# A change to a kernel

A Trainium2 kernel in raw Bass for eight cores. Each change is traced through the code before it is run; then its result is given, and at the end why.

## The inputs

From the reference program:

~~~python
kernel_name = 'mk_prb_d1_jaxref_1024_55f674'
~~~

The reference program's inputs, by name, type and shape, before any split over the cores:

~~~text
L0_attn_inputs: float32 [4, 8192, 1024]
L0_attn_W1: float32 [1024, 2048]
L0_attn_b1: float32 [2048]
L0_attn_W2: float32 [1024, 1024]
L0_attn_b2: float32 [1024]
L0_attn_conv_shared_weight: float32 [16, 15]
L0_ffn_w1: float32 [4096, 1024]
L0_ffn_conv_w: float32 [4096, 1, 3]
L0_ffn_conv_b: float32 [4096]
L0_ffn_w2: float32 [1024, 4096]
~~~

## The kernel

This version passes the check below.

~~~python
import numpy as np
import ml_dtypes
from contextlib import ExitStack
import concourse.bass as bass
import concourse.mybir as mybir
from concourse.bass_utils import run_bass_kernel_spmd
F32 = mybir.dt.float32
BF16 = mybir.dt.bfloat16
FP8 = mybir.dt.float8e4
I32 = mybir.dt.int32
Alu = mybir.AluOpType
Act = mybir.ActivationFunctionType
AX = mybir.AxisListType
D = 1024
E2 = 2048
HID = 4096
KC = 8
NH = 16
NK = 15
CORE_T = 4096
PADL = 128
HALO = 128
IN_T = PADL + CORE_T + HALO
NT = 33
NO = 32
NX = 4
TW = 143
MAGIC = 12582912.0
RSQ = 1597463007.0
WIN = 256
NW = 16
HC = 32
STEPS = NW * HC
FW = 272
FP = 288
LAG = 14
C_MX, C_S2 = 6, 8
RND0 = 12
WIDE = 36
def f1_slot(k):
    return k % 4 if k < WIDE else k % 3
def f1_free(k):
    prev = [m for m in range(max(0, k - 7), k) if f1_slot(m) == f1_slot(k)]
    return prev[-1] + 1 if prev else 0
NU = 64
RING = 8
KEPT = 16
SUM_AT = 17
QU_FROM = 18
MU_ORDER = list(range(KEPT, NU)) + [0] + list(range(1, KEPT))
QU_LOADS = [0] + list(range(KEPT, NU))
N_LOADS = NU + len(QU_LOADS)
def load_unit(n):
    return MU_ORDER[n] if n < NU else QU_LOADS[n - NU]
def load_slot(n):
    if n < NU:
        u = MU_ORDER[n]
        if 1 <= u < KEPT:
            return u - 8 if u >= 12 else 8 + u
        return n % RING
    r = n - NU
    return r % 4 if r >= 33 else r % RING
def load_count(n):
    return sum(load_slot(m) == load_slot(n) for m in range(n + 1))
def qu_load(u):
    return MU_ORDER.index(u) if 1 <= u < KEPT else NU + QU_LOADS.index(u)
def loads_after(u):
    n0 = qu_load(u)
    later = [n for n in range(n0 + 1, N_LOADS) if load_slot(n) == load_slot(n0)]
    return later[:1]
def bg_units(p):
    if 4 <= p < SUM_AT - 1:
        i = sum(mu_step(t) for t in range(4, p))
        return [("mu", u) for u in range(i, min(NU, i + mu_step(p)))]
    if QU_FROM <= p < NT:
        i = sum(qu_step(t) for t in range(QU_FROM, p))
        return [("qu", u) for u in range(i, i + qu_step(p))]
    return []
def qu_step(p):
    return 5 if p in (21, 25, 29, 31) else 4
def mu_step(p):
    return {4: 4, 15: 5}.get(p, 5 + p % 2)
def build_nc():
    nc = bass.Bass("TRN2", target_bir_lowering=False)
    ap = lambda name, shape, dt, kind: nc.dram_tensor(name, shape, dt, kind=kind).ap()
    x_h = ap("xin", [IN_T, D], F32, "ExternalInput")
    W1_h = ap("W1", [D, E2], F32, "ExternalInput")
    b1_h = ap("b1g", [128, 514], F32, "ExternalInput")
    W2_h = ap("W2", [D, D], F32, "ExternalInput")
    b2b_h = ap("b2b", [128, D], F32, "ExternalInput")
    csw_h = ap("cswr", [128, NH * NK], F32, "ExternalInput")
    w1T_h = ap("fw1t", [D, HID], F32, "ExternalInput")
    cw_h = ap("fcw", [128, HC * 3], F32, "ExternalInput")
    cb_h = ap("fcb", [128, HC], F32, "ExternalInput")
    w2T_h = ap("fw2t", [HID, D], F32, "ExternalInput")
    idb_h = ap("identb", [128, 128], BF16, "ExternalInput")
    out_h = ap("out", [CORE_T, D], F32, "ExternalOutput")
    scr_n = ap("scr_n", [(NT + 1) * 128, D], BF16, "Internal")
    scr_r = ap("scr_r", [CORE_T, D], F32, "Internal")
    scr_T = ap("scr_T", [128 * NH * TW], BF16, "Internal")
    ctx = ExitStack()
    ps = lambda name, shape, dt: ctx.enter_context(nc.psum_tensor(name, shape, dt))
    sem = lambda name: ctx.enter_context(nc.semaphore(name))
    sbk = lambda c, name, shape, dt=F32: c.enter_context(nc.sbuf_tensor(name, shape, dt))
    sb = lambda name, shape, dt=F32: sbk(ctx, name, shape, dt)
    q1 = sb("q1", [128, KC * HID], FP8)
    q2 = sb("q2", [128, HC * D], FP8)
    idb = sb("idb", [128, 128], BF16)
    idf = sb("idf", [128, 128])
    cwc = sb("cw_c", [128, HC * 3])
    cbc = sb("cb_c", [128, HC])
    qsum = sb("qsum", [128, 2 * 64])
    qsc = sb("qsc", [128, 8])
    rsp = sb("rsp", [128, 6], BF16)
    rspt = sb("rspt", [128, 4])
    onesb = sb("onesb", [128, 128], BF16)
    nTw = sb("nTw", [128, 2 * KC * FP], BF16)
    ca = ExitStack()
    sa = lambda name, shape, dt=F32: sbk(ca, name, shape, dt)
    W1s = sa("W1s", [128, KC * E2], BF16)
    xn = sa("xn", [128, D])
    xnT = sa("xnT", [128, 2 * D], BF16)
    xnb = sa("xnb", [128, D], BF16)
    nbf = sa("nbf", [128, 3 * D], BF16)
    sg = sa("sg", [128, 2 * 512])
    stg = sa("stg", [128, 4 * D])
    W2s = sa("W2s", [128, KC * D], BF16)
    convT = sa("convT", [128, KC * WIN], BF16)
    xglu = sa("xglu", [128, 5 * D], BF16)
    Tz = sa("Tz", [128, NH * TW], BF16)
    b2b = sa("b2b_c", [128, D])
    xr = sa("xr", [128, NX * D])
    rt = sa("rt", [128, 2 * D])
    brow = sa("brow", [128, 512], BF16)
    lnc = sa("lnc", [128, 4 * 24])
    ca.close()
    cf = ExitStack()
    sf = lambda name, shape, dt=F32: sbk(cf, name, shape, dt)
    tapA = sf("tapA", [128, 4 * WIN])
    y4 = sf("y4", [128, 2 * 4 * WIN])
    ab4 = sf("ab4", [128, 2 * 4 * WIN])
    mx = sf("mx", [128, 4 * WIN])
    mf = sf("mf", [128, WIN])
    srow = sf("srow", [128, WIN])
    s2b = sf("s2b", [128, 2 * WIN])
    fcol = sf("fcol", [128, 16])
    h2a = sf("h2a", [128, HC * WIN])
    h2b = sf("h2b", [128, HC * WIN])
    n2T = sf("n2T", [128, 2 * HC * 128], BF16)
    qt = sf("qt", [128, 2 * D])
    ro = sf("ro", [128, 2 * D])
    cf.close()
    h2 = [h2a, h2b]
    bk = [ps(f"bk{i}", [128, 512], F32) for i in range(6)]
    bT = ps("bT", [128, 1024], BF16)
    bC = ps("bC", [128, 512], F32)
    bTf = bT[:].bitcast(F32)
    q1f = q1[:].bitcast(F32)
    q2f = q2[:].bitcast(F32)
    land = [q1f[:, i * D:(i + 1) * D] for i in range(8)] + [q2f[:, i * D:(i + 1) * D] for i in range(8)]
    fex = rt[:, 0:240]
    fmx = rt[:, 240:256]
    b1f = rt[:, 512:1024]
    b1m = rt[:, 1024:1026]
    b1h = rt[:, 1536:1792].bitcast(BF16)
    stgb = stg[:].bitcast(BF16)
    Zs = stgb[:, 0:NH * 143]
    zrow = stgb[:, 4 * D:5 * D]
    xT2 = convT[:, 0:D]
    f1bank = [bk[0], bk[1], bk[2], bk[3]]
    f2bank = [(bk[3], bk[4]), (bk[5], bTf)]
    d_c = sem("d_filter_in")
    d_id = sem("d_identity")
    d_b1 = sem("d_b1_in")
    d_cw = sem("d_cw_consts")
    d_z = sem("d_zeros")
    d_t1 = sem("d_filter_stored")
    d_t2 = sem("d_toeplitz")
    d_w1 = [[sem(f"d_W1_{s}_{i}") for i in range(KC)] for s in range(2)]
    d_w2 = [sem(f"d_W2_{i}") for i in range(KC)]
    d_x = [sem(f"d_x{i}") for i in range(NX)]
    d_r = [sem("d_r0"), sem("d_r1")]
    d_n = [sem("d_n0"), sem("d_n1"), sem("d_n2")]
    d_bg = [sem(f"d_stage{i}") for i in range(8 + 12)]
    d_nw = [sem("d_win0"), sem("d_win1")]
    d_rl = [sem("d_resid0"), sem("d_resid1")]
    d_xa = [sem("d_x_added0"), sem("d_x_added1")]
    d_o = [sem("d_out0"), sem("d_out1")]
    p_set = sem("p_memsets")
    p_rs = sem("p_rstd")
    p_ch = sem("p_chain")
    p_q = sem("p_h_scaled")
    a_exp = sem("a_exp")
    a_w1 = sem("a_W1_cast")
    p_xb = sem("p_xn_bf16")
    a_xT = sem("a_xnT")
    a_sg = [sem("a_gate0"), sem("a_gate1")]
    a_cT = sem("a_convT")
    a_abs = sem("a_abs_sum")
    a_t = sem("a_w_scaled")
    a_q = sem("a_w_ternary")
    a_A = sem("a_tap_mid")
    a_h = sem("a_silu")
    a_ab = sem("a_abs_h")
    a_s2 = sem("a_s2b")
    v_ch = sem("v_chain")
    v_fs = sem("v_filter_shifted")
    v_f = sem("v_filter")
    v_bp = sem("v_b1_parts")
    v_id = sem("v_identity_f32")
    v_w1 = sem("v_W1_cast")
    p_w1 = sem("p_W1_cast")
    p_w2 = sem("p_W2_cast")
    v_bn = sem("v_stats")
    v_xn = sem("v_xn")
    v_n = sem("v_n_bf16")
    v_gl = [sem("v_glu0"), sem("v_glu1")]
    v_r = sem("v_attn")
    v_cl = sem("v_w_clipped")
    v_sp = sem("v_scale_split")
    v_qs = sem("v_scales")
    v_B = sem("v_tap_left")
    v_Y = sem("v_taps")
    v_m = sem("v_running_max")
    v_fo = sem("v_max_folded")
    v_sr = sem("v_scale_rows")
    v_q = sem("v_h_rounded")
    v_o = sem("v_out")
    t_x = sem("t_xnT")
    t_w = [sem("t_W1_set0"), sem("t_W1_set1")]
    t_cv = sem("t_conv")
    t_o = sem("t_W2")
    t_sc = sem("t_scale_sum")
    t_f1 = sem("t_ffn1")
    t_mx = sem("t_maxT")
    t_s2 = sem("t_scaleT")
    t_f2 = sem("t_ffn2")
    def slot_buf(i):
        if i < 4:
            return stg[:, i * D:(i + 1) * D]
        return land[i + 8] if i < 8 else land[i - 8]
    xs = lambda p: xr[:, (p % NX) * D:(p % NX + 1) * D]
    xv = lambda t: t.rearrange("p (k c) -> p k c", k=KC)
    def xnT_of(p):
        return xT2 if p == 2 else xnT[:, (p % 2) * D:(p % 2 + 1) * D]
    def w1_banks(p, s):
        return (bk[2 * p], bk[2 * p + 1]) if p < 3 else (bk[2 * s], bk[2 * s + 1])
    def conv_use(p, u):
        return 4 * ((p - 3) // 2) + u + 1
    def is_conv(p):
        return p % 2 == 1 and 3 <= p <= 33
    def is_w2(p):
        return p % 2 == 0 and 4 <= p <= 34
    def sp_n(e, p):
        e.wait_ge(v_n, p + 1)
        e.dma_start(out=scr_n[128 * (p + 1):128 * (p + 2), :],
                    in_=nbf[:, (p % 3) * D:(p % 3 + 1) * D]).then_inc(d_n[p % 3], 16)
    def sp_r(e, t):
        e.wait_ge(v_r, 2 * t + 2)
        e.dma_start(out=scr_r[t * 128:(t + 1) * 128, :], in_=rt[:, (t % 2) * D:(t % 2 + 1) * D]).then_inc(d_r[t % 2], 16)
    def sp_x(e, p):
        if p >= NX:
            e.wait_ge(v_xn, p - NX + 1)
        e.dma_start(out=xs(p), in_=x_h[PADL + 128 * p:PADL + 128 * (p + 1), :]).then_inc(d_x[p % NX], 16)
    def w1_load(e, s, kc):
        e.dma_start(out=land[s * KC + kc].rearrange("p (h c) -> p h c", h=2),
                    in_=W1_h[kc * 128:(kc + 1) * 128, :].rearrange("p (h c) -> p h c", h=2)[:, :, s * 512:(s + 1) * 512]
                    ).then_inc(d_w1[s][kc], 16)
    def sp_win(e, w):
        if w >= 2:
            e.wait_ge(t_f1, HC * (w - 1))
        nw = nTw[:, (w % 2) * KC * FP:(w % 2 + 1) * KC * FP].rearrange("p (k c) -> p k c", k=KC)
        r0 = 128 + WIN * w - 1
        e.dma_start_transpose(out=nw[:, :, 0:FW], in_=scr_n[r0:r0 + FW, :]).then_inc(d_nw[w % 2], 16)
    def sp_resid(e, t):
        if t >= 2:
            e.wait_ge(d_o[t % 2], 16 * (t // 2))
        o = (t % 2) * D
        e.dma_start(out=ro[:, o:o + D], in_=scr_r[t * 128:(t + 1) * 128, :]).then_inc(d_rl[t % 2], 16)
    def sp_out(e, t):
        e.wait_ge(v_o, 2 * t + 2)
        e.dma_start(out=out_h[t * 128:(t + 1) * 128, :], in_=ro[:, (t % 2) * D:(t % 2 + 1) * D]).then_inc(d_o[t % 2], 16)
    def w2_load(e, kc):
        if kc % 2 == 0:
            e.wait_ge(v_w1, kc // 2 + 1)
        else:
            e.wait_ge(a_w1, kc // 2 + 1)
        e.dma_start(out=land[kc], in_=W2_h[kc * 128:(kc + 1) * 128, :]).then_inc(d_w2[kc], 16)
    def sp(e):
        sp_x(e, 0)
        sp_x(e, 1)
        w1_load(e, 0, 0)
        sp_x(e, 2)
        for kc in range(2, KC, 2):
            w1_load(e, 0, kc)
        for kc in range(KC - 2):
            w1_load(e, 1, kc)
        sp_x(e, 3)
        for kc in range(KC - 2, KC):
            w1_load(e, 1, kc)
        e.wait_ge(v_f, 1)
        e.dma_start(out=scr_T.rearrange("(t c) -> t c", t=128), in_=Zs).then_inc(d_t1, 16)
        sp_x(e, 4)
        e.wait_ge(p_set, 3)
        e.dma_start(out=scr_n[120:128, :], in_=zrow[0:8, :]).then_inc(d_z, 16)
        sp_n(e, 0)
        sp_n(e, 1)
        sp_x(e, 5)
        for kc in range(4):
            w2_load(e, kc)
        sp_n(e, 2)
        sp_x(e, 6)
        e.wait_ge(d_t1, 16)
        e.dma_start(out=Tz[:, 0:NH * TW - 1],
                    in_=scr_T[0:128 * (NH * TW - 1)].rearrange("(t c) -> t c", t=128)).then_inc(d_t2, 16)
        for kc in range(4, KC):
            w2_load(e, kc)
        sp_n(e, 3)
        sp_x(e, 7)
        for p in range(3, 33):
            if is_w2(p - 1):
                sp_r(e, p - 4)
            if p + 5 < NT:
                sp_x(e, p + 5)
            if p + 1 < NT:
                sp_n(e, p + 1)
            if is_w2(p):
                sp_r(e, p - 4)
            if p in (24, 28):
                e.wait_ge(d_z, 16)
                e.wait_ge(d_n[0], 16 * 2)
                e.wait_ge(d_n[1], 16 * 2)
                e.wait_ge(d_n[2], 16 * 2)
                sp_win(e, (p - 24) // 4)
        for i in range(3):
            e.wait_ge(d_n[i], 16 * 11)
        sp_r(e, 29)
        sp_r(e, 30)
        sp_r(e, 31)
        e.wait_ge(d_r[0], 16 * 16)
        e.wait_ge(d_r[1], 16 * 16)
        sp_resid(e, 0)
        sp_resid(e, 1)
        for t in range(NO):
            if t % 2 == 0 and t // 2 + 2 < NW:
                sp_win(e, t // 2 + 2)
            sp_out(e, t)
            if t + 2 < NO:
                sp_resid(e, t + 2)
        e.wait_ge(d_o[0], 16 * 16)
        e.wait_ge(d_o[1], 16 * 16)
    def pool_rstd(e, p):
        c = (p % 4) * 24
        v, y, t = lnc[:, c + 14:c + 15], lnc[:, c + 15:c + 16], lnc[:, c + 16:c + 17]
        yi = y.bitcast(I32)
        e.wait_ge(v_bn, p + 1)
        base = 10 * p
        e.tensor_scalar(yi, v.bitcast(I32), -0.5, RSQ, Alu.mult, Alu.add).then_inc(p_ch, 1)
        for it in range(3):
            e.wait_ge(p_ch, base + 3 * it + 1)
            e.tensor_scalar(t, y, y, v, Alu.mult, Alu.mult).then_inc(p_ch, 1)
            e.wait_ge(p_ch, base + 3 * it + 2)
            e.tensor_scalar(t, t, -0.5, 1.5, Alu.mult, Alu.add).then_inc(p_ch, 1)
            e.wait_ge(p_ch, base + 3 * it + 3)
            e.tensor_tensor(y, y, t, Alu.mult).then_inc(p_ch, 1)
        e.wait_ge(p_ch, base + 10)
        e.nop().then_inc(p_rs, 1)
    def pool_xb(e, p):
        e.wait_ge(v_xn, p + 1)
        if p:
            e.wait_ge(t_x, p)
        e.tensor_copy(xnb[:], xn[:]).then_inc(p_xb, 1)
    def pool_w1(e, kc):
        e.wait_ge(d_w1[1][kc], 16)
        e.tensor_copy(W1s[:, kc * E2:(kc + 1) * E2].rearrange("p (h c) -> p h c", h=2)[:, :, 512:1024],
                      land[KC + kc].rearrange("p (h c) -> p h c", h=2)).then_inc(p_w1, 1)
    def pool_w2(e, kc):
        e.wait_ge(d_w2[kc], 16)
        e.tensor_copy(W2s[:, kc * D:(kc + 1) * D], land[kc]).then_inc(p_w2, 1)
    def pool_xr(e, t):
        e.wait_ge(d_rl[t % 2], 16 * (t // 2 + 1))
        o = (t % 2) * D
        e.dma_start(out=ro[:, o:o + D], in_=x_h[PADL + t * 128:PADL + (t + 1) * 128, :],
                    accum_op=Alu.add).then_inc(d_xa[t % 2], 16)
    def pool(e):
        e.memset(onesb[:], 1.0).then_inc(p_set, 1)
        e.memset(Zs, 0.0).then_inc(p_set, 1)
        e.memset(zrow, 0.0).then_inc(p_set, 1)
        pool_rstd(e, 0)
        pool_xb(e, 0)
        pool_rstd(e, 1)
        pool_xb(e, 1)
        pool_rstd(e, 2)
        pool_xb(e, 2)
        pool_w1(e, 0)
        pool_w1(e, 2)
        pool_w1(e, 4)
        pool_w1(e, 6)
        pool_rstd(e, 3)
        pool_xb(e, 3)
        e.dma_start(out=b2b[:], in_=b2b_h[:]).then_inc(d_cw, 16)
        e.dma_start(out=cwc[:], in_=cw_h[:]).then_inc(d_cw, 16)
        e.dma_start(out=cbc[:], in_=cb_h[:]).then_inc(d_cw, 16)
        pool_rstd(e, 4)
        pool_xb(e, 4)
        pool_rstd(e, 5)
        for kc in range(4):
            pool_w2(e, kc)
        for p in range(3, NT):
            if p + 2 < NT and p < 5:
                pool_xb(e, p + 2)
            if p == 3:
                for kc in range(4, KC):
                    pool_w2(e, kc)
            if p + 3 < NT:
                pool_rstd(e, p + 3)
            if p + 2 < NT and p >= 5:
                pool_xb(e, p + 2)
        e.wait_ge(v_r, 64)
        e.wait_ge(d_r[0], 16 * 16)
        e.wait_ge(d_r[1], 16 * 16)
        for w in range(NW):
            e.wait_ge(a_s2, w + 1)
            for c in range(8):
                ch8 = 8 * w + c
                t, hq = c // 4, c % 4
                if ch8 >= 2:
                    e.wait_ge(v_q, ch8 - 1)
                hin = h2[w % 2][:, hq * 8 * WIN:(hq + 1) * 8 * WIN].rearrange("p (h c) -> p h c", h=8)
                sv = s2b[:, (w % 2) * WIN + t * 128:(w % 2) * WIN + (t + 1) * 128]
                e.tensor_tensor(qt[:, (ch8 % 2) * D:(ch8 % 2 + 1) * D].rearrange("p (h c) -> p h c", h=8),
                                hin[:, :, t * 128:(t + 1) * 128], sv[:, None, :].to_broadcast([128, 8, 128]),
                                Alu.mult).then_inc(p_q, 1)
                if hq == 2:
                    pool_xr(e, 2 * w + t)
    def pe_tx(e, p):
        e.wait_ge(p_xb, p + 1)
        if p:
            e.wait_ge(a_xT, p)
        for kc in range(KC):
            i = e.transpose(bT[:, kc * 128:(kc + 1) * 128], xnb[:, kc * 128:(kc + 1) * 128], idb[:])
        i.then_inc(t_x, 1)
    def w1_cast_wait(e, s, kc):
        if kc % 2 == 0:
            e.wait_ge(p_w1 if s else v_w1, kc // 2 + 1)
        else:
            e.wait_ge(a_w1, 4 * s + kc // 2 + 1)
    def pe_w1(e, p, s, ks):
        g, a = w1_banks(p, s)
        xT = xnT_of(p)
        for kc in ks:
            if kc == 0:
                e.wait_ge(a_xT, p + 1)
                if p >= 3:
                    e.wait_ge(v_gl[s], p)
                    e.wait_ge(v_gl[1], p - 2)
                elif s == 1:
                    e.wait_ge(v_gl[0], p + 1)
            if p == 0:
                w1_cast_wait(e, s, kc)
            lhs = xT[:, kc * 128:(kc + 1) * 128]
            w = W1s[:, kc * E2:(kc + 1) * E2]
            first = kc == 0 and (s == 0 or p < 3)
            end = p >= 3 and s == 1 and kc == KC - 1
            e.matmul(g[:, 0:512], lhs, w[:, D + 512 * s:D + 512 * s + 512], start=first, stop=end,
                     skip_group_check=True)
            i = e.matmul(a[:, 0:512], lhs, w[:, 512 * s:512 * s + 512], start=first, stop=end,
                         skip_group_check=True)
        if p >= 3 and s == 1 and ks[-1] == KC - 1:
            i.then_inc(t_w[1], 1)
    def pe_bias_half(e, p, s):
        if p == 0 and s == 0:
            e.wait_ge(v_bp, 1)
            e.wait_ge(p_set, 1)
        g, a = w1_banks(p, s)
        for b, q in ((g, 2 + s), (a, s)):
            i = e.matmul(b[:, 0:512], onesb[32 * q:32 * q + 32, :], brow[32 * q:32 * q + 32, :],
                         start=False, stop=True, skip_group_check=True)
        i.then_inc(t_w[s], 1)
    def pe_bias(e, p):
        e.wait_ge(v_gl[1], p)
        for b, q in ((0, 2), (1, 0), (2, 3), (3, 1)):
            i = e.matmul(bk[b][:, 0:512], onesb[32 * q:32 * q + 32, :], brow[32 * q:32 * q + 32, :],
                         start=(b >= 2), stop=(b < 2), skip_group_check=True)
        i.then_inc(t_w[0], 1)
    def pe_conv(e, p, u):
        G = (p - 3) // 2
        n = conv_use(p, u)
        if n > 1:
            e.wait_ge(a_cT, n - 1)
        e.wait_ge(v_gl[u // 2], min(2 * G + 3, NT))
        if n == 1:
            e.wait_ge(d_t2, 16)
        for cc in range(2):
            for j, (tau, lo, hi, o) in enumerate(((2 * G, 7, 142, 0), (2 * G + 1, 0, 135, 121),
                                                  (2 * G + 2, 0, 7, 249), (2 * G - 1, 135, 142, 0))):
                if tau < 0:
                    continue
                for hp in range(2):
                    h = 4 * u + 2 * cc + hp
                    i = e.matmul(bC[hp * 64:(hp + 1) * 64, cc * 256 + o:cc * 256 + o + hi - lo],
                                 xglu[:, (tau % 5) * D + h * 64:(tau % 5) * D + (h + 1) * 64],
                                 Tz[:, h * TW + lo:h * TW + hi],
                                 start=(cc == 0 and j == 0), stop=True, skip_group_check=True)
        i.then_inc(t_cv, 1)
    def pe_w2(e, t):
        G = t // 2
        e.wait_ge(a_cT, 4 * G + 4)
        if t:
            e.wait_ge(v_r, 2 * t)
        else:
            e.wait_ge(v_gl[1], 3)
        for j in range(KC):
            if t == 0:
                e.wait_ge(p_w2, j + 1)
            lhs = convT[:, j * WIN + (t % 2) * 128:j * WIN + (t % 2 + 1) * 128]
            e.matmul(bk[4][:, 0:512], lhs, W2s[:, j * D:j * D + 512], start=(j == 0), stop=(j == KC - 1))
            i = e.matmul(bk[5][:, 0:512], lhs, W2s[:, j * D + 512:(j + 1) * D], start=(j == 0), stop=(j == KC - 1))
        i.then_inc(t_o, 1)
    def pe_f1(e, k):
        w, hc = k // HC, k % HC
        bank = f1bank[f1_slot(k)]
        if hc == 0:
            e.wait_ge(d_nw[w % 2], 16 * (w // 2 + 1))
        if k == 0:
            e.wait_ge(a_q, NU // 2)
            e.wait_ge(v_gl[0], NT)
            e.wait_ge(a_sg[1], NT)
        if f1_free(k):
            e.wait_ge(v_Y, f1_free(k))
        for kc in range(KC):
            o = ((w % 2) * KC + kc) * FP
            i = e.matmul(bank[:, 0:258], q1[:, kc * HID + hc * 128:kc * HID + (hc + 1) * 128],
                         nTw[:, o:o + 258], start=(kc == 0), stop=(kc == KC - 1))
        i.then_inc(t_f1, 1)
    def pe_f2(e, v):
        t, u = v // 16, v % 16
        s = t % 2
        b0, b1 = f2bank[s]
        if u == 0 and t >= 2:
            e.wait_ge(v_o, 2 * (t - 1))
        if v == 0:
            e.wait_ge(a_q, NU)
            e.wait_ge(v_gl[1], NT)
            e.wait_ge(v_r, 64)
        if u % 4 == 0:
            e.wait_ge(v_q, 4 * t + u // 4 + 1)
        for hc in (2 * u, 2 * u + 1):
            lhs = n2T[:, (s * HC + hc) * 128:(s * HC + hc + 1) * 128]
            e.matmul(b0[:, 0:512], lhs, q2[:, hc * D:hc * D + 512],
                     start=(hc == 0), stop=(hc == HC - 1))
            i = e.matmul(b1[:, 0:512], lhs, q2[:, hc * D + 512:(hc + 1) * D],
                         start=(hc == 0), stop=(hc == HC - 1))
        i.then_inc(t_f2, 1)
    def pe(e):
        e.wait_ge(d_id, 16)
        pe_tx(e, 0)
        pe_w1(e, 0, 0, range(0, 5))
        pe_tx(e, 1)
        pe_w1(e, 0, 0, range(5, KC))
        pe_bias_half(e, 0, 0)
        pe_w1(e, 1, 0, range(0, 4))
        pe_tx(e, 2)
        pe_w1(e, 1, 0, range(4, KC))
        pe_bias_half(e, 1, 0)
        pe_w1(e, 2, 0, range(0, KC))
        pe_bias_half(e, 2, 0)
        pe_w1(e, 0, 1, range(0, KC))
        pe_bias_half(e, 0, 1)
        pe_w1(e, 1, 1, range(0, KC))
        pe_bias_half(e, 1, 1)
        pe_tx(e, 3)
        pe_w1(e, 2, 1, range(0, KC))
        pe_bias_half(e, 2, 1)
        for p in range(3, NT):
            nx = p + 1 < NT
            if p % 2 == 1 and p >= 5:
                pe_w2(e, p - 4)
            if nx:
                pe_tx(e, p + 1)
            if is_conv(p) and p != SUM_AT:
                pe_conv(e, p, 0)
            if p == SUM_AT:
                e.wait_ge(v_sp, 1)
                e.wait_ge(a_cT, 4 * ((SUM_AT - 3) // 2))
                for k3 in range(3):
                    i = e.matmul(bC[:, 0:2], onesb[:], rsp[:, 2 * k3:2 * k3 + 2], start=(k3 == 0), stop=(k3 == 2))
                i.then_inc(t_sc, 1)
            pe_w1(e, p, 0, range(0, KC))
            pe_bias(e, p)
            if p == SUM_AT:
                e.wait_ge(v_qs, 1)
                pe_conv(e, p, 0)
            if is_conv(p):
                pe_conv(e, p, 1)
            if is_w2(p):
                pe_w2(e, p - 4)
            pe_w1(e, p, 1, range(0, 4))
            if is_conv(p):
                pe_conv(e, p, 2)
            pe_w1(e, p, 1, range(4, KC))
            if is_conv(p):
                pe_conv(e, p, 3)
        pe_w2(e, 29)
        for u in range(4):
            pe_conv(e, 33, u)
            pe_f1(e, u)
        pe_w2(e, 30)
        pe_f1(e, 4)
        pe_f1(e, 5)
        pe_w2(e, 31)
        for k in range(STEPS + HC + LAG):
            w, j = k // HC - 1, k % HC
            if 0 <= w < NW and j == C_MX:
                if w == 0:
                    e.wait_ge(v_id, 1)
                e.wait_ge(v_fo, w + 1)
                if w:
                    e.wait_ge(a_s2, w)
                for t in range(2):
                    i = e.transpose(bC[:, t * 128:(t + 1) * 128], mf[:, t * 128:(t + 1) * 128], idf[:])
                i.then_inc(t_mx, 1)
            if 0 <= w < NW and j == C_S2:
                e.wait_ge(v_sr, w + 1)
                for t in range(2):
                    i = e.transpose(bC[:, 256 + t * 128:256 + (t + 1) * 128], srow[:, t * 128:(t + 1) * 128], idf[:])
                i.then_inc(t_s2, 1)
            if k % 2 == 0:
                if 6 <= k < STEPS:
                    pe_f1(e, k)
                    pe_f1(e, k + 1)
                v = k - HC - LAG
                if v >= 0:
                    pe_f2(e, v)
                    pe_f2(e, v + 1)
    def bg_load(e, n):
        u = load_unit(n)
        if u < 32:
            src = w1T_h[(u // 4) * 128:(u // 4 + 1) * 128, (u % 4) * D:(u % 4 + 1) * D]
        else:
            src = w2T_h[(u - 32) * 128:(u - 31) * 128, :]
        e.dma_start(out=slot_buf(load_slot(n)), in_=src).then_inc(d_bg[load_slot(n)], 16)
    def act_mu(e, n):
        buf = slot_buf(load_slot(n))
        e.wait_ge(d_bg[load_slot(n)], 16 * load_count(n))
        u = load_unit(n)
        out = buf
        if 1 <= u < KEPT:
            out = land[0]
            e.wait_ge(a_abs, n)
        e.activation(out, buf, Act.Abs, accum_out=qsum[:, u:u + 1]).then_inc(a_abs, 1)
        m = n + RING - 1
        if n == 0:
            e.wait_ge(p_w1, KC // 2)
            e.wait_ge(a_w1, KC)
            for m in range(4, RING):
                bg_load(e, m)
        else:
            e.wait_ge(a_abs, n)
            if m == NU - KEPT + 1:
                e.wait_ge(p_w2, KC)
            if m < NU + 4:
                bg_load(e, m)
    def act_bg(e, kind, u):
        if kind == "mu":
            act_mu(e, u)
            return
        n = qu_load(u)
        buf = slot_buf(load_slot(n))
        e.wait_ge(d_bg[load_slot(n)], 16 * load_count(n))
        if u == 0:
            e.wait_ge(v_qs, 1)
        e.activation(buf, buf, Act.Copy, bias=MAGIC, scale=qsc[:, 2 + u // 32:3 + u // 32]).then_inc(a_t, 1)
        if u:
            act_bg_fin(e, u - 1)
    def act_bg_fin(e, u):
        buf = slot_buf(load_slot(qu_load(u)))
        e.wait_ge(v_cl, u + 1)
        if u < 32:
            dst = q1[:, (u // 4) * HID + (u % 4) * D:(u // 4) * HID + (u % 4 + 1) * D]
        else:
            dst = q2[:, (u - 32) * D:(u - 31) * D]
        e.activation(dst, buf, Act.Copy, bias=-MAGIC, saturate=False).then_inc(a_q, 1)
        if u >= 1:
            for n in loads_after(u - 1):
                e.wait_ge(a_q, u)
                bg_load(e, n)
    def act_xT(e, p):
        e.wait_ge(t_x, p + 1)
        if p >= 3:
            e.wait_ge(t_w[1], p - 1)
        e.activation(xnT_of(p), bT[:], Act.Copy).then_inc(a_xT, 1)
    def act_sig(e, p, s):
        e.wait_ge(t_w[s], p + 1)
        if p:
            e.wait_ge(v_gl[s], p)
        e.activation(sg[:, s * 512:(s + 1) * 512], w1_banks(p, s)[0][:, 0:512], Act.Sigmoid).then_inc(a_sg[s], 1)
    def act_cv(e, p, u):
        n = conv_use(p, u)
        e.wait_ge(t_cv, n)
        if u == 0 and n > 1:
            e.wait_ge(t_o, 2 * ((p - 3) // 2))
        e.activation(convT[:, 2 * u * WIN:(2 * u + 2) * WIN], bC[:, 0:512], Act.Copy).then_inc(a_cT, 1)
    def act_A(e, k):
        hc = k % HC
        bank = f1bank[f1_slot(k)]
        e.wait_ge(t_f1, k + 1)
        if k >= 4:
            e.wait_ge(v_Y, k - 3)
        e.activation(tapA[:, (k % 4) * WIN:(k % 4 + 1) * WIN], bank[:, 1:1 + WIN], Act.Identity,
                     bias=cbc[:, hc:hc + 1], scale=cwc[:, hc * 3 + 1:hc * 3 + 2]).then_inc(a_A, 1)
    def act_silu(e, Q):
        w, q = Q // 8, Q % 8
        e.wait_ge(v_Y, 4 * Q + 4)
        if w >= 2 and q == 0:
            e.wait_ge(p_q, 8 * (w - 1))
        if Q == 8:
            e.wait_ge(d_r[0], 16 * 16)
            e.wait_ge(d_r[1], 16 * 16)
        e.activation(h2[w % 2][:, q * 1024:(q + 1) * 1024], y4[:, (Q % 2) * 1024:(Q % 2 + 1) * 1024],
                     Act.Silu).then_inc(a_h, 1)
    def act_abs(e, Q):
        w, q = Q // 8, Q % 8
        e.wait_ge(a_h, Q + 1)
        if Q >= 2:
            e.wait_ge(v_m, 7 * ((Q - 2) // 8) + max((Q - 2) % 8, 1))
        e.activation(ab4[:, (Q % 2) * 1024:(Q % 2 + 1) * 1024], h2[w % 2][:, q * 1024:(q + 1) * 1024],
                     Act.Abs).then_inc(a_ab, 1)
    def act_w1(e, s, ks):
        for kc in ks:
            e.wait_ge(d_w1[s][kc], 16)
            e.activation(W1s[:, kc * E2:(kc + 1) * E2].rearrange("p (h c) -> p h c", h=2)[:, :, s * 512:(s + 1) * 512],
                         land[s * KC + kc].rearrange("p (h c) -> p h c", h=2), Act.Copy).then_inc(a_w1, 1)
    def act(e):
        e.dma_start(out=idb[:], in_=idb_h[:]).then_inc(d_id, 16)
        e.dma_start(out=rt[:, 512:1026], in_=b1_h[:]).then_inc(d_b1, 16)
        e.dma_start(out=fex, in_=csw_h[:]).then_inc(d_c, 16)
        for kc in range(1, KC, 2):
            w1_load(e, 0, kc)
        e.wait_ge(v_fs, 1)
        e.activation(fex, fex, Act.Exp).then_inc(a_exp, 1)
        act_w1(e, 0, (1,))
        act_xT(e, 0)
        act_w1(e, 0, (3, 5))
        act_xT(e, 1)
        act_w1(e, 0, (7,))
        act_xT(e, 2)
        act_sig(e, 0, 0)
        act_sig(e, 1, 0)
        act_w1(e, 1, (1, 3))
        act_sig(e, 2, 0)
        act_w1(e, 1, (5, 7))
        act_sig(e, 0, 1)
        act_sig(e, 1, 1)
        act_xT(e, 3)
        e.wait_ge(d_t1, 16)
        e.wait_ge(d_z, 16)
        for n in range(4):
            bg_load(e, n)
        for p in range(3, 34):
            units = bg_units(p)
            conv = is_conv(p) and p < NT
            if 1 <= p <= NT:
                act_sig(e, p - 1, 1)
            if is_conv(p - 1):
                act_cv(e, p - 1, 3)
            if conv:
                for kind, u in units[0:1]:
                    act_bg(e, kind, u)
            if p + 1 < NT:
                act_xT(e, p + 1)
            if conv:
                act_cv(e, p, 0)
                for kind, u in units[1:2]:
                    act_bg(e, kind, u)
            elif p < NT:
                for kind, u in units[0:1]:
                    act_bg(e, kind, u)
                act_sig(e, p, 0)
                for kind, u in units[1:2]:
                    act_bg(e, kind, u)
            if p < NT and conv:
                act_sig(e, p, 0)
                act_cv(e, p, 1)
                act_cv(e, p, 2)
                for kind, u in units[2:]:
                    act_bg(e, kind, u)
            else:
                for kind, u in units[2:]:
                    act_bg(e, kind, u)
            if units and units[-1] == ("qu", NU - 1):
                act_bg_fin(e, NU - 1)
        e.wait_ge(t_w[1], NT)
        e.wait_ge(v_gl[1], NT)
        for i in range(3):
            e.wait_ge(d_n[i], 16 * 11)
        for u in range(4):
            act_cv(e, 33, u)
            act_A(e, u)
        for k in range(STEPS + HC + LAG):
            w, j = k // HC - 1, k % HC
            if 4 <= k < STEPS:
                act_A(e, k)
            if k >= 4 and k % 4 == 0 and k // 4 - 1 < STEPS // 4:
                act_silu(e, k // 4 - 1)
            if k >= 4 and k % 4 == 1 and k // 4 - 1 < STEPS // 4:
                act_abs(e, k // 4 - 1)
            if 0 <= w < NW and j == C_S2:
                e.wait_ge(t_s2, w + 1)
                if w >= 2:
                    e.wait_ge(p_q, 8 * (w - 1))
                e.activation(s2b[:, (w % 2) * WIN:(w % 2 + 1) * WIN], bC[:, 256:512], Act.Copy).then_inc(a_s2, 1)
    chain = [0]
    def ch(i):
        chain[0] += 1
        i.then_inc(v_ch, 1)
    def cw(e):
        e.wait_ge(v_ch, chain[0])
    def dve_filter_shift(e):
        f3 = fex.rearrange("p (a b) -> p a b", b=NK)
        m3 = fmx.rearrange("p (a b) -> p a b", b=1)
        e.wait_ge(d_c, 16)
        ch(e.reduce_max(m3, f3, AX.X))
        cw(e)
        e.tensor_sub(f3, f3, m3.to_broadcast([128, NH, NK])).then_inc(v_fs, 1)
    def dve_filter(e):
        f3 = fex.rearrange("p (a b) -> p a b", b=NK)
        m3 = fmx.rearrange("p (a b) -> p a b", b=1)
        e.wait_ge(a_exp, 1)
        ch(e.reduce_sum(m3, f3, AX.X))
        cw(e)
        ch(e.reciprocal(fmx, fmx))
        cw(e)
        e.wait_ge(p_set, 2)
        e.tensor_mul(Zs.rearrange("p (a b) -> p a b", b=143)[:, :, 0:NK], f3,
                     m3.to_broadcast([128, NH, NK])).then_inc(v_f, 1)
    def dve_b1_parts(e):
        e.wait_ge(d_b1, 16)
        ch(e.tensor_copy(b1h, b1f))
        cw(e)
        ch(e.scalar_tensor_tensor(b1f, b1h, b1m[:, 0:1], b1f, Alu.mult, Alu.add))
        cw(e)
        ch(e.tensor_copy(b1h, b1f))
        cw(e)
        ch(e.scalar_tensor_tensor(b1f, b1h, b1m[:, 1:2], b1f, Alu.mult, Alu.add))
        cw(e)
        e.tensor_copy(brow[:], b1f).then_inc(v_bp, 1)
    def dve_w1(e, s, ks):
        for kc in ks:
            e.wait_ge(d_w1[s][kc], 16)
            e.tensor_copy(W1s[:, kc * E2:(kc + 1) * E2].rearrange("p (h c) -> p h c", h=2)[:, :, s * 512:(s + 1) * 512],
                          land[s * KC + kc].rearrange("p (h c) -> p h c", h=2)).then_inc(v_w1, 1)
    def ln_a(e, p):
        c = (p % 4) * 24
        e.wait_ge(d_x[p % NX], 16 * (p // NX + 1))
        ch(e.bn_stats(lnc[:, c:c + 6], xs(p)[:, 0:512]))
        ch(e.bn_stats(lnc[:, c + 6:c + 12], xs(p)[:, 512:1024]))
        cw(e)
        ch(e.bn_aggr(lnc[:, c + 12:c + 14], lnc[:, c:c + 12]))
        cw(e)
        e.tensor_scalar_add(lnc[:, c + 14:c + 15], lnc[:, c + 13:c + 14], 1e-5).then_inc(v_bn, 1)
    def ln_b(e, p):
        c = (p % 4) * 24
        e.wait_ge(p_rs, p + 1)
        if p:
            e.wait_ge(v_n, p)
        e.tensor_scalar(xn[:], xs(p), lnc[:, c + 12:c + 13], lnc[:, c + 15:c + 16],
                        Alu.subtract, Alu.mult).then_inc(v_xn, 1)
    def ln_q(e, p):
        c = (p % 4) * 24
        e.wait_ge(v_xn, p + 1)
        ch(e.reduce_max(lnc[:, c + 17:c + 18], xn[:], AX.X, apply_absolute_value=True))
        cw(e)
        ch(e.tensor_scalar(lnc[:, c + 18:c + 19], lnc[:, c + 17:c + 18], 1e-5, 1.0 / 127.0, Alu.max, Alu.mult))
        cw(e)
        ch(e.reciprocal(lnc[:, c + 19:c + 20], lnc[:, c + 18:c + 19]))
        cw(e)
    def ln_c(e, p):
        c = (p % 4) * 24
        e.wait_ge(p_xb, p + 1)
        ch(e.tensor_scalar(xn[:], xn[:], lnc[:, c + 19:c + 20], MAGIC, Alu.mult, Alu.add))
        cw(e)
        if p >= 3:
            e.wait_ge(d_n[p % 3], 16 * (p // 3))
        e.tensor_scalar(nbf[:, (p % 3) * D:(p % 3 + 1) * D], xn[:], MAGIC, lnc[:, c + 18:c + 19], Alu.subtract, Alu.mult).then_inc(v_n, 1)
    def dve_glu(e, p, s):
        e.wait_ge(a_sg[s], p + 1)
        n = p - 5
        if n >= 0:
            G = (n - 1) // 2 + 1 if n % 2 else n // 2
            e.wait_ge(t_cv, min(4 * G + 2 * s + 2, 64))
        e.tensor_tensor(xglu[:, (p % 5) * D + 512 * s:(p % 5) * D + 512 * s + 512],
                        w1_banks(p, s)[1][:, 0:512], sg[:, s * 512:(s + 1) * 512], Alu.mult).then_inc(v_gl[s], 1)
    def dve_r(e, t):
        e.wait_ge(t_o, t + 1)
        if t == 0:
            e.wait_ge(d_cw, 48)
            e.wait_ge(v_f, 1)
        if t >= 2:
            e.wait_ge(d_r[t % 2], 16 * (t // 2))
        r = rt[:, (t % 2) * D:(t % 2 + 1) * D]
        e.tensor_add(r[:, 0:512], bk[4][:, 0:512], b2b[:, 0:512]).then_inc(v_r, 1)
        e.tensor_add(r[:, 512:1024], bk[5][:, 0:512], b2b[:, 512:1024]).then_inc(v_r, 1)
    def dve_clip(e, kind, u):
        if kind == "mu":
            return
        buf = slot_buf(load_slot(qu_load(u)))
        e.wait_ge(a_t, u + 1)
        e.tensor_scalar(buf, buf, MAGIC + 1.0, MAGIC - 1.0, Alu.min, Alu.max).then_inc(v_cl, 1)
    def dve_scales_split(e):
        e.wait_ge(a_abs, NU)
        S = qsc[:, 0:2]
        ch(e.reduce_sum(S.rearrange("p (a b) -> p a b", b=1),
                        qsum[:, 0:64].rearrange("p (a b) -> p a b", b=32), AX.X))
        cw(e)
        ch(e.tensor_copy(rsp[:, 0:2], S))
        cw(e)
        ch(e.tensor_copy(rspt[:, 0:2], rsp[:, 0:2]))
        cw(e)
        ch(e.tensor_sub(rspt[:, 2:4], S, rspt[:, 0:2]))
        cw(e)
        ch(e.tensor_copy(rsp[:, 2:4], rspt[:, 2:4]))
        cw(e)
        ch(e.tensor_copy(rspt[:, 0:2], rsp[:, 2:4]))
        cw(e)
        ch(e.tensor_sub(rspt[:, 2:4], rspt[:, 2:4], rspt[:, 0:2]))
        cw(e)
        e.tensor_copy(rsp[:, 4:6], rspt[:, 2:4]).then_inc(v_sp, 1)
    def dve_scales(e):
        e.wait_ge(t_sc, 1)
        ch(e.tensor_scalar(qsc[:, 0:2], bC[:, 0:2], 1.0 / (HID * D), 1e-5, Alu.mult, Alu.max))
        cw(e)
        ch(e.reciprocal(qsc[:, 2:4], qsc[:, 0:2]))
        e.wait_ge(d_cw, 48)
        ch(e.tensor_scalar_mul(cwc[:], cwc[:], qsc[:, 0:1]))
        cw(e)
        e.nop().then_inc(v_qs, 1)
    def tap_bufs(k):
        return (f1bank[f1_slot(k)], (k % HC) * 3, tapA[:, (k % 4) * WIN:(k % 4 + 1) * WIN],
                y4[:, (k % 8) * WIN:(k % 8 + 1) * WIN])
    def dve_tap_left(e, k):
        bank, c, A, Y = tap_bufs(k)
        e.wait_ge(a_A, k + 1)
        e.scalar_tensor_tensor(A, bank[:, 0:WIN], cwc[:, c:c + 1], A, Alu.mult, Alu.add).then_inc(v_B, 1)
    def dve_tap_right(e, k):
        bank, c, A, Y = tap_bufs(k)
        e.wait_ge(v_B, k + 1)
        if k >= 8 and k % 4 == 0:
            e.wait_ge(a_h, k // 4 - 1)
        e.scalar_tensor_tensor(Y, bank[:, 2:2 + WIN], cwc[:, c + 2:c + 3], A,
                               Alu.mult, Alu.add).then_inc(v_Y, 1)
    def dve_max(e, Q):
        w, q = Q // 8, Q % 8
        if q == 0:
            return
        e.wait_ge(a_ab, Q + 1)
        b0, b1 = ab4[:, 0:1024], ab4[:, 1024:2048]
        if q == 1:
            if w:
                e.wait_ge(v_fo, w)
            e.tensor_max(mx[:], b0, b1).then_inc(v_m, 1)
        else:
            e.wait_ge(v_m, 7 * w + q - 1)
            e.tensor_max(mx[:], mx[:], b1 if q % 2 else b0).then_inc(v_m, 1)
    def dve_fold(e, w):
        e.wait_ge(v_m, 7 * w + 7)
        ch(e.tensor_max(mx[:, 0:512], mx[:, 0:512], mx[:, 512:1024]))
        cw(e)
        if w:
            e.wait_ge(t_mx, w)
        e.tensor_max(mf[:], mx[:, 0:256], mx[:, 256:512]).then_inc(v_fo, 1)
    def dve_s2(e, w):
        e.wait_ge(t_mx, w + 1)
        o = (w % 2) * 8
        am, c2, s2, ec = (fcol[:, o + 2 * i:o + 2 * i + 2] for i in range(4))
        ch(e.reduce_max(am.rearrange("p (a b) -> p a b", b=1),
                        bC[:, 0:256].rearrange("p (a b) -> p a b", b=128), AX.X))
        cw(e)
        ch(e.tensor_scalar(c2, am, 1e-5, 1.0 / 127.0, Alu.max, Alu.mult))
        cw(e)
        ch(e.reciprocal(s2, c2))
        cw(e)
        if w:
            e.wait_ge(t_s2, w)
        e.tensor_copy(srow[:].rearrange("p (a b) -> p a b", b=128),
                      s2.rearrange("p (a b) -> p a b", b=1).to_broadcast([128, 2, 128])).then_inc(v_sr, 1)
        if w >= 2:
            e.wait_ge(v_o, 4 * (w - 1))
        ch(e.tensor_scalar_mul(ec, c2, qsc[:, 1:2]))
    def dve_round(e, c8):
        t, hq = c8 // 4, c8 % 4
        e.wait_ge(p_q, c8 + 1)
        if t >= 2:
            e.wait_ge(t_f2, 16 * (t - 2) + 4 * (hq + 1))
        o = ((t % 2) * HC + 8 * hq) * 128
        e.tensor_scalar(n2T[:, o:o + 1024], qt[:, (c8 % 2) * D:(c8 % 2 + 1) * D], MAGIC, MAGIC,
                        Alu.add, Alu.subtract).then_inc(v_q, 1)
    def dve_out(e, t):
        w = t // 2
        e.wait_ge(t_f2, 16 * (t + 1))
        e.wait_ge(d_xa[t % 2], 16 * (t // 2 + 1))
        if t % 2 == 0:
            cw(e)
        ec = fcol[:, (w % 2) * 8 + 6 + t % 2:(w % 2) * 8 + 7 + t % 2]
        r = ro[:, (t % 2) * D:(t % 2 + 1) * D]
        b = f2bank[t % 2]
        for i in range(2):
            rr = r[:, i * 512:(i + 1) * 512]
            e.scalar_tensor_tensor(rr, b[i][:, 0:512], ec, rr, Alu.mult, Alu.add).then_inc(v_o, 1)
    def dve(e):
        ln_a(e, 0)
        dve_b1_parts(e)
        dve_filter_shift(e)
        ln_b(e, 0)
        ln_a(e, 1)
        dve_w1(e, 0, (0,))
        ln_q(e, 0)
        dve_w1(e, 0, (2,))
        ln_a(e, 2)
        ln_c(e, 0)
        ln_b(e, 1)
        dve_w1(e, 0, (4,))
        ln_q(e, 1)
        dve_filter(e)
        ln_c(e, 1)
        dve_w1(e, 0, (6,))
        ln_b(e, 2)
        ln_q(e, 2)
        dve_glu(e, 0, 0)
        ln_c(e, 2)
        dve_glu(e, 1, 0)
        dve_glu(e, 2, 0)
        ln_a(e, 3)
        dve_glu(e, 0, 1)
        ln_b(e, 3)
        ln_q(e, 3)
        ln_c(e, 3)
        ln_a(e, 4)
        dve_glu(e, 1, 1)
        ln_b(e, 4)
        ln_q(e, 4)
        ln_c(e, 4)
        ln_a(e, 5)
        e.tensor_copy(idf[:], idb[:]).then_inc(v_id, 1)
        for p in range(3, NT + 1):
            units = bg_units(p)
            dve_glu(e, p - 1, 1)
            if p + 3 < NT and p >= 5:
                ln_a(e, p + 3)
            if p == SUM_AT:
                dve_scales(e)
            for kind, u in units[0:1]:
                dve_clip(e, kind, u)
            if p % 2 == 0:
                if p < NT:
                    dve_glu(e, p, 0)
                if p + 2 < NT:
                    ln_b(e, p + 2)
                    ln_q(e, p + 2)
                if is_w2(p):
                    dve_r(e, p - 4)
                for kind, u in units[1:2]:
                    dve_clip(e, kind, u)
            else:
                if p + 2 < NT:
                    ln_b(e, p + 2)
                    ln_q(e, p + 2)
                for kind, u in units[1:2]:
                    dve_clip(e, kind, u)
                if p < NT:
                    dve_glu(e, p, 0)
                if is_w2(p - 1):
                    dve_r(e, p - 4)
            if p + 2 < NT:
                ln_c(e, p + 2)
            if p < 5:
                ln_a(e, p + 3)
            for kind, u in units[2:]:
                dve_clip(e, kind, u)
            if p == SUM_AT - 1:
                dve_scales_split(e)
        for k in range(STEPS + HC + LAG + 4):
            if k < STEPS and k % 2 == 1:
                dve_tap_left(e, k - 1)
                dve_tap_left(e, k)
                dve_tap_right(e, k - 1)
                dve_tap_right(e, k)
            if k == 4:
                dve_r(e, 30)
            if k == 6:
                dve_r(e, 31)
            if k >= 6 and (k - 6) % 4 == 0 and (k - 6) // 4 < STEPS // 4:
                dve_max(e, (k - 6) // 4)
            w, j = k // HC - 1, k % HC
            if 0 <= w < NW and j == C_MX - 3:
                dve_fold(e, w)
            if 0 <= w < NW and j == C_MX - 1:
                dve_s2(e, w)
            c8 = k - HC - RND0
            if c8 >= 0 and c8 % 4 == 0 and c8 // 4 < 8 * NW:
                dve_round(e, c8 // 4)
            t = k - HC - LAG - 17
            if t >= 0 and t % 16 == 0 and t // 16 < NO:
                dve_out(e, t // 16)
    with nc.Block() as block:
        @block.sync
        def _(e):
            sp(e)
        @block.vector
        def _(e):
            dve(e)
        @block.scalar
        def _(e):
            act(e)
        @block.gpsimd
        def _(e):
            pool(e)
        @block.tensor
        def _(e):
            pe(e)
    ctx.close()
    return nc
def prep_inputs(L0_attn_inputs, L0_attn_W1, L0_attn_b1, L0_attn_W2, L0_attn_b2,
                L0_attn_conv_shared_weight, L0_ffn_w1, L0_ffn_conv_w, L0_ffn_conv_b,
                L0_ffn_w2):
    x = np.asarray(L0_attn_inputs, dtype=np.float32)
    W1 = np.ascontiguousarray(np.asarray(L0_attn_W1, np.float32))
    b1 = np.asarray(L0_attn_b1, np.float32)
    W2 = np.ascontiguousarray(np.asarray(L0_attn_W2, np.float32))
    b2 = np.asarray(L0_attn_b2, np.float32)
    csw = np.asarray(L0_attn_conv_shared_weight, np.float32)
    fw1 = np.ascontiguousarray(np.asarray(L0_ffn_w1, np.float32))
    fcw = np.asarray(L0_ffn_conv_w, np.float32)
    fcb = np.asarray(L0_ffn_conv_b, np.float32)
    fw2 = np.ascontiguousarray(np.asarray(L0_ffn_w2, np.float32))
    b1g = np.zeros((128, 514), np.float32)
    for q in range(4):
        b1g[32 * q:32 * q + 3, 0:512] = b1.reshape(4, 512)[q]
        b1g[32 * q + 1:32 * q + 3, 512] = -1.0
        b1g[32 * q + 2, 513] = -1.0
    b2b = np.ascontiguousarray(np.broadcast_to(b2[None, :], (128, D)))
    ident = np.eye(128, dtype=np.float32).astype(ml_dtypes.bfloat16)
    def csw_rep(flip):
        c = csw if flip else csw[:, ::-1]
        return np.ascontiguousarray(np.broadcast_to(c.reshape(1, NH * NK), (128, NH * NK)))
    def cw_rep(flip):
        c = fcw[:, 0, ::-1] if flip else fcw[:, 0, :]
        return np.ascontiguousarray(c.reshape(HC, 128, 3).transpose(1, 0, 2).reshape(128, HC * 3))
    cb_rs = np.ascontiguousarray(fcb.reshape(HC, 128).T)
    fw1t = np.ascontiguousarray(fw1.T)
    fw2t = np.ascontiguousarray(fw2.T)
    in_maps = []
    for c in range(8):
        b, h = c // 2, c % 2
        xb = x[b]
        if h == 1:
            xb = xb[::-1]
        xpad = np.zeros((IN_T, D), np.float32)
        xpad[PADL:PADL + CORE_T] = xb[0:CORE_T]
        xpad[PADL + CORE_T:] = xb[CORE_T:CORE_T + HALO]
        in_maps.append({
            "xin": np.ascontiguousarray(xpad),
            "W1": W1, "b1g": b1g, "W2": W2, "b2b": b2b,
            "cswr": csw_rep(h == 1),
            "fw1t": fw1t, "fcw": cw_rep(h == 1), "fcb": cb_rs, "fw2t": fw2t,
            "identb": ident,
        })
    return in_maps
def kernel(L0_attn_inputs, L0_attn_W1, L0_attn_b1, L0_attn_W2, L0_attn_b2,
           L0_attn_conv_shared_weight, L0_ffn_w1, L0_ffn_conv_w, L0_ffn_conv_b,
           L0_ffn_w2):
    in_maps = prep_inputs(L0_attn_inputs, L0_attn_W1, L0_attn_b1, L0_attn_W2,
                          L0_attn_b2, L0_attn_conv_shared_weight, L0_ffn_w1,
                          L0_ffn_conv_w, L0_ffn_conv_b, L0_ffn_w2)
    nc = build_nc()
    res = run_bass_kernel_spmd(nc, in_maps, core_ids=list(range(8)))
    x = np.asarray(L0_attn_inputs)
    B, S, _ = x.shape
    out = np.empty((B, S, D), np.float32)
    for c in range(8):
        b, h = c // 2, c % 2
        oc = np.asarray(res.results[c]["out"])
        if h == 0:
            out[b, 0:CORE_T] = oc
        else:
            out[b, CORE_T:] = oc[::-1]
    return out
~~~

## The check

Each version is built for the chip and then run in the instruction-level simulator with its race detector on. The run must end, and the outputs must be finite and agree with the reference within bounds. A version can fail by a data race, a semaphore race, a deadlock, NaN or inf, wrong values, a read of memory that it has not written, or a refusal by the build. The simulator fills memory that was never written with NaN and refuses most reads of bytes that still belong to an earlier tile.

## Change 1, to the kernel above

~~~diff
--- before.py
+++ after.py
@@ -37,6 +37,13 @@
 C_MX, C_S2 = 6, 8
 RND0 = 12
 WIDE = 36
+HELP = (10, 38)
+def helped(k):
+    return HELP[0] <= k <= HELP[1] and k % 2 == 0
+def n_helped(k):
+    return sum(helped(m) for m in range(k + 1))
+def n_left(k):
+    return k + 1 - n_helped(k)
 def f1_slot(k):
     return k % 4 if k < WIDE else k % 3
 def f1_free(k):
@@ -151,6 +158,7 @@
     ro = sf("ro", [128, 2 * D])
     cf.close()
     h2 = [h2a, h2b]
+    tapL = s2b
     bk = [ps(f"bk{i}", [128, 512], F32) for i in range(6)]
     bT = ps("bT", [128, 1024], BF16)
     bC = ps("bC", [128, 512], F32)
@@ -220,6 +228,8 @@
     v_sp = sem("v_scale_split")
     v_qs = sem("v_scales")
     v_B = sem("v_tap_left")
+    a_L = sem("a_tap_left")
+    p_L = sem("p_tap_left")
     v_Y = sem("v_taps")
     v_m = sem("v_running_max")
     v_fo = sem("v_max_folded")
@@ -377,6 +387,12 @@
     def pool_w2(e, kc):
         e.wait_ge(d_w2[kc], 16)
         e.tensor_copy(W2s[:, kc * D:(kc + 1) * D], land[kc]).then_inc(p_w2, 1)
+    def pool_left(e, k):
+        n = n_helped(k)
+        A = tapA[:, (k % 4) * WIN:(k % 4 + 1) * WIN]
+        e.wait_ge(a_A, k + 1)
+        e.wait_ge(a_L, n)
+        e.tensor_tensor(A, A, tapL[:, (n % 2) * WIN:(n % 2 + 1) * WIN], Alu.add).then_inc(p_L, 1)
     def pool_xr(e, t):
         e.wait_ge(d_rl[t % 2], 16 * (t // 2 + 1))
         o = (t % 2) * D
@@ -419,6 +435,9 @@
         e.wait_ge(v_r, 64)
         e.wait_ge(d_r[0], 16 * 16)
         e.wait_ge(d_r[1], 16 * 16)
+        for k in range(HELP[0], HELP[1] + 1):
+            if helped(k):
+                pool_left(e, k)
         for w in range(NW):
             e.wait_ge(a_s2, w + 1)
             for c in range(8):
@@ -709,6 +728,13 @@
             e.wait_ge(v_Y, k - 3)
         e.activation(tapA[:, (k % 4) * WIN:(k % 4 + 1) * WIN], bank[:, 1:1 + WIN], Act.Identity,
                      bias=cbc[:, hc:hc + 1], scale=cwc[:, hc * 3 + 1:hc * 3 + 2]).then_inc(a_A, 1)
+    def act_L(e, k):
+        hc = k % HC
+        n = n_helped(k)
+        if n > 2:
+            e.wait_ge(p_L, n - 2)
+        e.activation(tapL[:, (n % 2) * WIN:(n % 2 + 1) * WIN], f1bank[f1_slot(k)][:, 0:WIN], Act.Copy,
+                     scale=cwc[:, hc * 3:hc * 3 + 1]).then_inc(a_L, 1)
     def act_silu(e, Q):
         w, q = Q // 8, Q % 8
         e.wait_ge(v_Y, 4 * Q + 4)
@@ -801,6 +827,8 @@
             w, j = k // HC - 1, k % HC
             if 4 <= k < STEPS:
                 act_A(e, k)
+                if helped(k):
+                    act_L(e, k)
             if k >= 4 and k % 4 == 0 and k // 4 - 1 < STEPS // 4:
                 act_silu(e, k // 4 - 1)
             if k >= 4 and k % 4 == 1 and k // 4 - 1 < STEPS // 4:
@@ -944,7 +972,10 @@
         e.scalar_tensor_tensor(A, bank[:, 0:WIN], cwc[:, c:c + 1], A, Alu.mult, Alu.add).then_inc(v_B, 1)
     def dve_tap_right(e, k):
         bank, c, A, Y = tap_bufs(k)
-        e.wait_ge(v_B, k + 1)
+        if helped(k):
+            e.wait_ge(p_L, n_helped(k))
+        else:
+            e.wait_ge(v_B, n_left(k))
         if k >= 8 and k % 4 == 0:
             e.wait_ge(a_h, k // 4 - 1)
         e.scalar_tensor_tensor(Y, bank[:, 2:2 + WIN], cwc[:, c + 2:c + 3], A,
@@ -1081,7 +1112,8 @@
                 dve_scales_split(e)
         for k in range(STEPS + HC + LAG + 4):
             if k < STEPS and k % 2 == 1:
-                dve_tap_left(e, k - 1)
+                if not helped(k - 1):
+                    dve_tap_left(e, k - 1)
                 dve_tap_left(e, k)
                 dve_tap_right(e, k - 1)
                 dve_tap_right(e, k)
~~~

### Trace

1. The diff by hunk.
- Constants: `HELP = (10, 38)`, with `helped`, `n_helped`, `n_left`. Even steps 10..38 are helped, 15 in all.
- `tapL = s2b`: a second name for the [128, 512] fp32 buffer, two slots of 256.
- Semaphores `a_L`, `p_L` are added.
- `pool_left`: GpSimd adds a `tapL` slot into a `tapA` slot in place, incrementing `p_L`.
- Pool program: the 15 calls stand before the `for w` loop.
- `act_L`: ScalarE writes a `tapL` slot from the ffn1 PSUM bank, incrementing `a_L`; called right after `act_A(k)`.
- `dve_tap_right`: waits on `p_L` for helped steps, otherwise `v_B >= n_left(k)`.
- DVE loop: `dve_tap_left(k - 1)` is skipped when helped.

2. Counts. k=10 gives n=1, slot 1; k=12 gives n=2, slot 0; k=24 gives n=8, slot 0; k=36 gives n=14, slot 0; k=38 gives n=15, slot 1. For `v_B`, odd steps and even steps outside the range still increment. k=9: `n_left`=10, increments 10. k=11: 12-1=11, and the tenth helper-free increment was k=9, so k=11 is the eleventh. k=39: 40-15=25, increments 10 + 15 (11,13,...,39) = 25. k=511: 512-15=497, matching. Each of the three semaphores is raised by one engine, in order, so each value names one instruction.

3. Arithmetic and operands. The old left tap was `bank[:, 0:WIN] * cwc[c] + A`. `act_L` forms `bank[:, 0:WIN]` times `cwc[hc*3]`, and Pool adds it to A. This is the same column and the same 0:256 window; the right tap is untouched. `Act.Copy` with a [128,1] pointer scale already appears in `act_bg`, and ACTIVATE takes a per-partition scale. Pool touches only `tapA` and `s2b`, both SBUF, so the GpSimd ban on PSUM is respected. Its partitions are each core's own.

4. Is `s2b` free as early as k=10, when its former first write came at k=40? It overlays phase A memory. Offsets in the `cf` stack: tapA 0-4096, y4 to 12288, ab4 to 20480, mx to 24576, mf to 25600, srow to 26624, s2b 26624-28672. In the `ca` stack `W1s` covers 0-32768, so `s2b` lies wholly inside `W1s`. Its last readers are the matmuls of `pe_w1(32, 1)`, whose last one does `t_w[1]`+1. Counts: three from `pe_bias_half` at p=0..2, thirty from p=3..32, total 33. ACT executes `e.wait_ge(t_w[1], NT)` before its FFN steps. `W1s` writers precede those matmuls by `v_w1`, `a_w1`, `p_w1`. The early write is ordered.

5. Reuse of `tapL` slots. n=3 (k=14) executes `e.wait_ge(p_L, n - 2)`, i.e. 1, the read of n=1 in the same slot. n=15 waits 13. n=1 and n=2 have no earlier tenant. Pool reads slot n after `a_L >= n`, and the next write to that slot cannot pass `p_L >= n`. Consistent.

6. Return of the buffer to `s2b`. The w=0 scale write is at k=32+8=40, slot 0, where Pool reads n=14 (k=36). `act_L(38)` waited only for `p_L` 13, so does anything cover 14? In ACT's iteration 40, `act_silu(9)` comes first and waits `v_Y >= 40`. The DVE reached 40 through `dve_tap_right(38)`, which waits `p_L >= 15`. Both slots are read out before the scale write. The w=1 write at k=72 is later still. No `act_L` follows k=38, so no scale is overwritten.

7. `tapA` hazards. For k=10, slot 2: ACT writes, Pool waits `a_A >= 11`, updates, `p_L`=1; DVE waits 1, reads, `v_Y`=11. `act_A(14)` waits `v_Y >= 11`. The same holds for k=36 to 40 with 37. For a helped step DVE loses its direct `a_A` wait, but `p_L` carries it, since Pool waited for `a_A`.

8. PSUM banks. Two engines reading one bank and quadrant raise a collision, per the Trainium skill's PSUM page, reads against reads included. `act_L(10)` reads bk[2]. DVE's first access to bank 2 for k=10 is `dve_tap_right(10)`, after `p_L`=1, hence after `a_L`=1. Meanwhile DVE may do `dve_tap_left(11)` on bk[3]. At the slot change: 35 uses bk[3], 36 bk[0], 37 bk[1], 38 bk[2]; neighbours differ. For the PE's next write, `f1_free(14)`=11 gives `v_Y >= 11`; `f1_free(38)`=35, from step 34; `f1_free(39)`=37, from step 36; k=41 reuses bk[2] after `v_Y` 39. Each implies the helper's read is over.

9. Could Pool be late for k=10 and form a cycle? Pool first needs `v_r >= 64` and both `d_r` at 256. `dve_r(31)` runs in DVE iteration 6, before iteration 11 waits on `p_L`. It needs `pe_w2(31)`, issued before PE's main loop, after `v_r` 62 from DVE iteration 4. SP then stores tiles 30 and 31 with no wait on FFN progress beyond `v_r`. So Pool arrives.

10. Running cycle check. ACT k=10: A10, L10. k=11: A11 (`v_Y` 8). k=12: A12 (`v_Y` 9), L12 unwaited, then `act_silu(2)` waits `v_Y` 12, needing `p_L` 1 and `a_A` 12, both already issued. k=14: L14 needs `p_L` 1. k=36: L36 needs `p_L` 12, then `act_silu(8)` needs `v_Y` 36, from step 34, `p_L` 13, L34 issued earlier. k=40: `act_silu(9)` needs `p_L` 15, L38 issued. Each wait looks backwards in ACT's order.

11. DVE/PE tail: `dve_s2(0)` at 37 follows right taps 36 and 37; it waits `t_mx`, which PE issues at k=38 before `pe_f1(38)`, after `v_fo` from DVE iteration 35. `pe_f1(39)` needs `v_Y` 37, already done. PE k=40 needs `v_sr` 1. Pool then takes `a_s2 >= 1` with its helper queue drained, since `p_L` 15 precedes that ACT write. No cycle.

12. Weighing: the riskiest new access is the early and shared use of `s2b`. `e.wait_ge(t_w[1], NT)` closes its start, and `e.wait_ge(v_Y, 4 * Q + 4)` in `act_silu(9)` closes its end. Counts, banks and progress agree, so the forecast is a pass.

Verdict before the run: it passes the check (chance of passing: 93 in 100).

### Result

The version passed the check.

## Why change 1 passed

A near version failed with a data race:

~~~text
RaceCondition: Single-core race (core 0)
WRITE(tapL) without proper synchronization with prior op READ(rt) that updates d_r0 to 256, but this WRITE only waited on d_r0 >= 240. The prior op is SDMA packets on HWDGE queue of SP (qSPDynamicHW) engines 0,1,2,3,4,5,6,7,8,9,10,11,12,13,14,15 (#121 on engine 0).
Prior Instruction I-282 :  SP DMACopy out=[dt.float32@scr_r_set+3932160:[[1024, 128], [1, 1024]]] in=[dt.float32@rt_set:[[2048, 128], [1, 1024]]] queue=qSPDynamicHW mode=Copy oob_is_err=True cce_op=AluOpType.bypass single_packet=False ant_dge_precooked=True  update:S[d_r0]+=16
[cut]
~~~

From that version to this one:

~~~diff
--- before.py
+++ after.py
@@ -157,7 +157,7 @@
     qt = sf("qt", [128, 2 * D])
     ro = sf("ro", [128, 2 * D])
-    tapL = sf("tapL", [128, 2 * WIN])
     cf.close()
     h2 = [h2a, h2b]
+    tapL = s2b
     bk = [ps(f"bk{i}", [128, 512], F32) for i in range(6)]
     bT = ps("bT", [128, 1024], BF16)
~~~

The weakest place is where the helper's products live. Their first write, `act_L(10)`, comes long before `s2b`'s former first use at k=40.

Summed in declaration order, `s2b` is bytes 26624-28672 of the shared region, inside `W1s` (0-32768). ACT passes `e.wait_ge(t_w[1], NT)` before its first FFN step. The 33rd count comes from the last `W1s` matmul, so nothing still reads those bytes. At the other end, `act_silu(9)` waits `v_Y >= 40`, hence `p_L >= 15`, before the k=40 scale write.

The near version gave `tapL` its own place after `ro`: 127040-129088, inside the first half of `rt` (125408-129504). That half is the source of the store of t=30; the message's offset 3932160 is 30*128*1024. That store raises `d_r0` to 256. ACT had learned only 240, through DVE's wait in `dve_r(30)`. Its own wait for 256 stands in `act_silu` at `Q == 8`, k=36. Pool waits for 256 before adding, but that does not hold ACT's first two `act_L` writes. The message cuts off the writer, likely `act_L(10)`.

The deciding rule, from the message, is that a compute write over a DMA's source must be ordered after that DMA's completion; here ACT had to know more than `d_r0` 240, which left the t=30 store open. `tapL = s2b` moves the write to bytes whose last reader ACT already waits for. A chip run: not run.

The trace in hindsight. The forecast was right. Step 4 decided it: it places `s2b` inside `W1s` and counts `t_w[1]` to 33, which recounts correctly. Step 10 has one false phrase: "needs `v_Y` 36, from step 34". The 36th count is posted by `dve_tap_right(35)`; step 34 posts 35. Its conclusion stands, since `p_L` 13 is still needed and L34 is already issued. The counts in steps 2, 5, 6, 8, 9 and 11 recount as written. The pass settles, for the simulator, that the early use of `s2b` and its return at k=40 are ordered and that the helper loop makes progress.

To carry over. When a change adds a scratch buffer over reused memory, compute its byte range, find the last reader of the old tenant, an outgoing DMA included, and check that the engine making the first write waits for that reader's final count, itself or through a semaphore that an engine raises after such a wait; another engine's wait that the writer has not yet learned of does not cover it.
